# A change to a kernel

A Trainium2 kernel in raw Bass. Each change is traced through the code before it is run; then its result is given, and at the end why.

## The inputs

From the reference program:

~~~python
kernel_name = 'mk_vit_tower_d1_tok_img1024_r4_3a5fec'
~~~

The reference program's inputs, by name, type and shape:

~~~text
x: float32 [32, 3, 96, 96]
L0_tok_W_lin: float32 [256, 768]
L0_tok_b_lin: float32 [256]
L0_tok_class_token: float32 [1, 1, 256]
L0_tok_position_embeddings: float32 [1, 37, 256]
L0_attn_Wq: float32 [256, 256]
L0_attn_Wk: float32 [256, 256]
L0_attn_Wv: float32 [256, 256]
L0_attn_Wc: float32 [256, 256]
L0_ffn_w1: float32 [1024, 256]
L0_ffn_conv_w: float32 [1024, 1, 3]
L0_ffn_conv_b: float32 [1024]
L0_ffn_w2: float32 [256, 1024]
~~~

## The kernel

This version passes the check below. Parts that the changes do not touch are left out, as marked.

~~~python
import concourse.bass as bass
from concourse import mybir
from contextlib import ExitStack
def vit_tower(nc: bass.Bass, x, w_lin, b_lin, cls, pos, wq, wk, wv, wc, w1, conv_w, conv_b, w2, out):
    fp32 = mybir.dt.float32
    fp32r = mybir.dt.float32r
    bf16 = mybir.dt.bfloat16
    ALU = mybir.AluOpType
    ACT = mybir.ActivationFunctionType
    AX = mybir.AxisListType
    P = 128
    B, C, H, W = x.shape
    D, F = w_lin.shape
    HID = w1.shape[0]
    PS = 16
    HP, WP = H // PS, W // PS
    L = HP * WP + 1
    KF = F // P
    KD = D // P
    KH = HID // P
    HB = 16
    NHALF = B // HB
    TI = P // L
    SIZES = [8, 9, 9, 6]
    assert sum(SIZES) == B
    G = len(SIZES)
    FIRST = [sum(SIZES[:g]) for g in range(G)]
    T = [n * L for n in SIZES]
    TILES = [[(i * L, min(TI, n - i) * L) for i in range(0, n, TI)] for n in SIZES]
    NT = [len(tiles) for tiles in TILES]
    DONE = [sum(NT[:g]) for g in range(G + 1)]
    TM, NTM = max(T), max(NT)
    R = TI * L
    EPS_LN, EPS_K, EPS_Q = 1e-5, 1e-6, 1e-5
    ROUND = 1.5 * 2.0 ** 23
    QMAX = 127.0
    BANK = 512
    NPAIR = 4
    BY_POOL = (1, 3)
    def tiles(name, g):
        return [(name + "01", g)] + [(name + "2", g)] * (NT[g] > 2)
# ... lines 42 to 56 stand in the diff
    pair_of = {key: n % NPAIR for n, key in enumerate(ring)}
    before = {key: ring[n - NPAIR] for n, key in enumerate(ring) if n >= NPAIR}
    with ExitStack() as ctx:
        def sb(name, shape, dt=fp32):
            return ctx.enter_context(nc.sbuf_tensor(name, shape, dt))
        def channels(name, k, dt=fp32, at=None, pitch=None):
            flat = sb(name, [P, k * TM], dt)[:, :] if at is None else at.bitcast(dt)
            if pitch:
                return lambda g: flat[:, :k * pitch].rearrange("p (k t) -> p k t", k=k)[:, :, :T[g]]
            return lambda g: flat[:, :k * T[g]].rearrange("p (k t) -> p k t", k=k)
        def sem(name):
            return ctx.enter_context(nc.semaphore(name))
        x_flat = sb("x_flat", [P, C * PS * W])
        x_sb = x_flat[:HB * HP, :].rearrange("p (c m) -> p c m", c=C)
# ... lines 71 to 77 stand in the diff
        w2T = sb("w2T", [P, KH, D], bf16)
        cw_sb = sb("cw_sb", [P, KH, 3])
        cb_sb = sb("cb_sb", [P, KH])
        pos_sb = sb("pos_sb", [R, D])
        add_sb = sb("add_sb", [R, D])
# ... lines 83 to 89 stand in the diff
        busy = sb("busy", [P, 2 * P], bf16)
        wabs = sb("wabs", [P, 2])
        wmean = sb("wmean", [P, 2])
        wscale = sb("wscale", [P, 2])
        wstep = sb("wstep", [P, 2])
        xT = sb("xT", [P, KF, B * L])
        h1 = sb("h1", [R, 2, NTM, D])
        h2_all = sb("h2", [P, 3, NTM, D])
        h2 = h2_all[:R]
        o_sb = sb("o_sb", [R, 2, NTM, D])
        stats = sb("stats", [R, NTM, 6])
        mv = sb("mv", [R, NTM, 2])
        var1 = sb("var1", [R, NTM])
        nmean1 = sb("nmean1", [R, NTM])
# ... lines 104 to 112 stand in the diff
        tq = channels("tq", KD)
        o_t = channels("o_t", KD, fp32, x_flat[:, KD * TM:2 * KD * TM])
        stats2 = sb("stats2", [R, NTM, 6])
        mv2 = sb("mv2", [R, NTM, 2])
        var2 = sb("var2", [R, NTM])
        nmean2 = sb("nmean2", [R, NTM])
        rstd2 = sb("rstd2", [R, NTM])
        cen = sb("cen", [R, NTM, D])
        cmax = sb("cmax", [R, NTM])
        amax1 = sb("amax1", [R, NTM])
        step1 = sb("step1", [R, NTM])
        inv1 = sb("inv1", [R, NTM])
        fac1 = sb("fac1", [R, NTM])
        qr = sb("qr", [R, NTM, D])
        xq = sb("xq", [R, NTM, D])
        even = [t + t % 2 for t in T]
        xq_parts = [sb(name, [P, KD * max(even)], fp32r) for name in ("xq_hi", "xq_lo")]
        hi_padded, lo_padded = (
            lambda g, flat=flat: flat[:, :KD * even[g]].rearrange("p (k t) -> p k t", k=KD) for flat in xq_parts)
        xq_hi, xq_lo = (lambda g, part=part: part(g)[:, :, :T[g]] for part in (hi_padded, lo_padded))
        y_flat = sb("y", [P, KH * TM])
# ... lines 134 to 140 stand in the diff
        step2 = sb("step2", [R, 2, NTM])
        s_rep = sb("s_rep", [R, NTM, P])
        s_row = sb("s_row", [P, TM])
        z_flat = sb("z", [P, KH * TM])
        z = channels("z", KH, fp32, z_flat[:, :], TM)
        w1_sb = z_flat[:, :KH * D]
        w2_sb = y_flat[:, :KD * HID]
        q2 = channels("q2", KH, bf16, pitch=TM)
        spare = xT[:, :, :].rearrange("p k t -> p (k t)")
        last = [spare[:, i * KH * TM:(i + 1) * KH * TM] for i in range(2)] + [spare[:, 2 * KH * TM:2 * KH * TM + KH * TM // 2]]
        act_of, z_of, q2_of = ([buf(g) for g in range(G - 1)] + [channels("", KH, dt, at)(G - 1)] for buf, dt, at in (
            (act_h, fp32, last[0]), (z, fp32, last[1]), (q2, bf16, last[2])))
        pairs = [ctx.enter_context(nc.psum_tensor(f"pair{i}", [P, 2, BANK], fp32)) for i in range(NPAIR)]
        def pair(key):
            return pairs[pair_of[key]]
        x_in = [[sem(f"x_in{h}_{c}") for c in range(C)] for h in range(NHALF)]
# ... lines 157 to 175 stand in the diff
        qr_ok, xq_ok, hi_ok, lo_ok = (sem(n) for n in ("qr_ok", "xq_ok", "hi_ok", "lo_ok"))
        tap1_ok, tap0_ok, conv_ok, silu_ok, hmax_ok, am2_ok, amc2_ok, inv2_ok, step2_ok, rep_ok, row_ok = (
            sem(n) for n in ("tap1_ok", "tap0_ok", "conv_ok", "silu_ok", "hmax_ok", "am2_ok", "amc2_ok", "inv2_ok",
                             "step2_ok", "rep_ok", "row_ok"))
        z_ok, q2_ok, out_ok, mv_init = sem("z_ok"), sem("q2_ok"), sem("out_ok"), sem("mv_init")
        nm1_ok = sem("nm1_ok")
        xTv_ok = sem("xTv_ok")
        busy_ok = sem("busy_ok")
        tap2_ok, tap2_added, zv_ok, regrouped, gate_ok, hmaxh_ok, down_ok, last_ok = (
            sem(n) for n in (
            "tap2_ok", "tap2_added", "zv_ok", "regrouped", "gate_ok", "hmaxh_ok", "down_ok", "last_ok"))
        def roots1(g):
            return DONE[2] + g - 1
        def emptied(key):
            what, n = key[0], (key[1] if len(key) > 1 else 0)
            two, all_ = DONE[n] + min(2, NT[n]), DONE[n + 1]
# ... lines 192 to 198 stand in the diff
                "f2_01": (down_ok, two), "f2_2": (down_ok, all_),
            }[what]
        def by_pool(f, i):
            return i in BY_POOL and (f, i) < (G - 2, 1)
        def own_taps(f, i):
# ... lines 204 to 206 left out
        x_v = x.rearrange("b c (hp p) w -> c b hp (p w)", p=PS)
        xT_v = xT[:, :, :].rearrange("p k (b l) -> p k b l", l=L)
# ... lines 209 to 211 left out
        def _(sp):
            def load_x(half):
                for c in range(C):
                    if half >= 1:
                        sp.wait_ge(patches_ok, (half - 1) * C + c + 1)
# ... lines 217 to 224 stand in the diff
            sp.dma_start(wc_sb[:, :, :], wc.rearrange("(k p) e -> p k e", p=P)).then_inc(wc_in, 16)
            sp.dma_start(cw_sb[:, :, :], conv_w.rearrange("(p j) o k -> p j (o k)", j=KH)).then_inc(conv_in, 16)
            sp.dma_start(cb_sb[:, :], conv_b.rearrange("(p j) -> p j", j=KH)).then_inc(conv_in, 16)
            load_x(1)
            for f in range(G):
                start = FIRST[f] * L
                for j, (t0, n) in enumerate(TILES[f]):
                    if f < G - 1:
                        sp.wait_ge(out_ok, DONE[f] + j + 1)
                    else:
                        sp.wait_ge(last_ok, j + 1)
                    wide = n - n % 16 if n % 16 <= 10 else 96
                    sp.dma_start(out_v[start + t0:start + t0 + wide, :],
                                 o_sb[:wide, f % 2, j, :]).then_inc(stored[f % 2], 16)
                    sp.dma_start(out_v[start + t0 + wide:start + t0 + n, :],
                                 o_sb[wide:n, f % 2, j, :]).then_inc(stored[f % 2], 16)
            for par in range(2):
                sp.wait_ge(stored[par], 32 * sum(NT[par::2]))
        @block.gpsimd
        def _(pool):
            nc.gpsimd.memset(ident[:, :], 0.0).then_inc(ident_z, 1)
            pool.wait_ge(ident_z, 1)
            nc.gpsimd.affine_select(out=ident[:, :], in_=ident[:, :], compare_op=ALU.not_equal, fill=1.0, base=0,
                                    pattern=[[-1, P]], channel_multiplier=1).then_inc(ident_ok, 1)
            nc.gpsimd.memset(xT_v[:, :, :, 0], 0.0).then_inc(xT_zero, 1)
            pool.wait_ge(ident_ok, 1)
            nc.gpsimd.tensor_copy(ident_b[:, :], ident[:, :]).then_inc(identb_ok, 1)
# ... lines 252 to 260 stand in the diff
            nc.gpsimd.tensor_tensor(pos_sb[:, :], pos_sb[:, :], add_sb[:, :], ALU.add).then_inc(pos_ok, 1)
            def inv_root_tile(g, j):
                pool.wait_ge(var1_ok, DONE[g] + j + 1)
                nc.gpsimd.tensor_tensor(rstd1[:, j:j + 1], var1[:, j:j + 1], minus_half[:R, j:j + 1],
                                        ALU.pow).then_inc(rstd1_ok, 1)
            def normalise_tile(g, j):
                n = TILES[g][j][1]
                pool.wait_ge(nm1_ok, 1)
                pool.wait_ge(rstd1_ok, DONE[g] + j + 1)
                nc.gpsimd.tensor_scalar(hn[:n, j, :], h1[:n, g % 2, j, :], nmean1[:n, j:j + 1], rstd1[:n, j:j + 1],
                                        ALU.add, ALU.mult).then_inc(hn_ok, 1)
            def inv_root(var, rstd, var_ok, rstd_ok, g):
                pool.wait_ge(var_ok, roots1(g) if var is var1 else g + 1)
                nc.gpsimd.tensor_tensor(rstd[:, :], var[:, :], minus_half[:R, :], ALU.pow).then_inc(rstd_ok, 1)
            def regroup(half):
                for c in range(C):
                    pool.wait_ge(x_in[half][c], 16)
                    pool.wait_ge(x_ps, (half - 1) * KF + (c + 1) * KF // C)
                    nc.gpsimd.tensor_scalar(x_r[:, c, :, :].rearrange("r w (p q) -> r w p q", q=PS),
                                            x_sb[:, c, :].rearrange("r (p w q) -> r w p q", p=PS, q=PS), 1.0, 1.0,
                                            ALU.mult, ALU.mult).then_inc(regrouped, 1)
            def normalise(g):
                if g >= 1:
                    pool.wait_ge(hnT_ps, g)
                pool.wait_ge(rstd1_ok, roots1(g))
                for j, (t0, n) in enumerate(TILES[g]):
                    nc.gpsimd.tensor_scalar(hn[:n, j, :], h1[:n, g % 2, j, :], nmean1[:n, j:j + 1],
                                            rstd1[:n, j:j + 1], ALU.add, ALU.mult).then_inc(hn_ok, 1)
            def centre(g):
                if g >= 1:
                    pool.wait_ge(qr_ok, DONE[g])
# ... lines 292 to 364 left out
        def _(pe):
            def take(key):
                if key in before:
                    pe.wait_ge(*emptied(before[key]))
                    if before[key][0] == "x":
                        pe.wait_ge(xTv_ok, before[key][1] * KF + before[key][2] + 1)
                return pair(key)
# ... lines 372 to 374 left out
            def transpose_lin():
# ... lines 376 to 379 left out
                for n in range(2):
                    ps = take(("lin", n))
                    for k in range(4 * n, min(4 * n + 4, KF)):
                        for d in range(KD):
                            at = (k % 2) * D + d * P
                            last = nc.tensor.transpose(ps[:, (k % 4) // 2, at:at + P], lin_sb[:, d, k * P:(k + 1) * P],
                                                       ident[:, :])
                    last.then_inc(lin_ps, 1)
            def transpose_x(half):
                for k in range(KF):
                    c, f0 = k // 2, (k % 2) * P
                    ps = take(("x", half, k))
                    if half == 0 and k % 2 == 0:
                        keep_busy(ps, (18, 8, 12)[c])
                    pe.wait_ge(regrouped if half else patches_ok, c + 1)
                    n = HB * HP
                    for wp in range(WP):
                        at = (wp % 3) * n
                        last = nc.tensor.transpose(ps[:, wp // 3, at:at + n], x_r[:, c, wp, f0:f0 + P], ident[:n, :n])
                    last.then_inc(x_ps, 1)
            def embed(g, j):
                t0, n = TILES[g][j]
# ... lines 402 to 404 left out
                for copied in (xT_ok, xTv_ok):
                    pe.wait_ge(copied, KF * ((FIRST[g] + (t0 + n) // L - 1) // HB + 1))
                for k in range(KF):
                    last = nc.tensor.matmul(ps[:n, j % 2, :D], xT[:, k, FIRST[g] * L + t0:FIRST[g] * L + t0 + n], linT[:, k, :],
                                            start=(k == 0), stop=(k == KF - 1))
                last.then_inc(emb_ps, 1)
            def to_channels(g, key, src, src_ok, signal):
                ps = take((key, g))
                for j, (t0, n) in enumerate(TILES[g]):
                    pe.wait_ge(src_ok, DONE[g] + j + 1)
# ... lines 415 to 428 stand in the diff
                    if j != 1:
                        ps = take(("wc01" if j == 0 else "wc2", g))
                    for d in range(KD):
                        last = nc.tensor.matmul(ps[:n, j % 2, :D], o_t(g)[:, d, t0:t0 + n], wc_sb[:, d, :],
                                                start=(d == 0), stop=(d == KD - 1))
                    last.then_inc(wc_ps, 1)
            def ffn_up(f, i):
# ... lines 436 to 438 left out
                ps = take(("f1", f, i))
                for b in range(2):
                    n = 0
                    for part in (hi_padded, lo_padded):
                        for d in range(KD):
                            last = nc.tensor.matmul(ps[:, b, :even[f]], w1T[:, d, 2 * i + b, :], part(f)[:, d, :],
                                                    start=(n == 0), stop=(n == 2 * KD - 1))
                            n += 1
                last.then_inc(f1_ps, 1)
            def ffn_max(f):
                pe.wait_ge(hmax_ok, f + 1)
                ps = take(("scale", f))
                for j, (t0, n) in enumerate(TILES[f]):
                    last = nc.tensor.transpose(ps[:n, 0, j * P:(j + 1) * P], hmax[:, t0:t0 + n], ident[:, :])
                last.then_inc(max_ps, 1)
            def ffn_row(f):
                pe.wait_ge(rep_ok, f + 1)
                ps = pair(("scale", f))
                for j, (t0, n) in enumerate(TILES[f]):
                    last = nc.tensor.transpose(ps[:, 1, t0:t0 + n], s_rep[:n, j, :], ident[:n, :n])
                last.then_inc(row_ps, 1)
# ... lines 460 to 462 left out
            def down_chunks(f, banks, k0, k1):
                for k in range(k0, k1):
                    pe.wait_ge(q2_ok, KH // 2 * f + k // 2 + 1)
                    for ps, (t0, n) in banks:
                        last = nc.tensor.matmul(ps[:n, :D], q2_of[f][:, k, t0:t0 + n], w2T[:, k, :],
# ... lines 468 to 477 left out
            def weight_sum():
                pe.wait_ge(wabs_ok, 2)
                pe.wait_ge(ones_ok, 1)
                ps = take(("wsum",))
                nc.tensor.matmul(ps[:, 0, 0:2], ones[:, :], wabs[:, :], start=True, stop=True).then_inc(wsum_ps, 1)
            def transpose_up_weights():
                pe.wait_ge(identb_ok, 1)
                pe.wait_ge(w1q_ok, 1)
                ps = take(("w1T",))[:, :, :].bitcast(bf16)
                for d in range(KD):
                    for k in range(KH):
                        last = nc.tensor.transpose(ps[:, d, k * P:(k + 1) * P], w1q[:, k, d * P:(d + 1) * P],
                                                   ident_b[:, :])
                last.then_inc(w1T_ps, 1)
            def transpose_down_weights():
# ... lines 493 to 495 left out
                for k in range(KH):
                    for d in range(KD):
                        at = (k % 4) * D + d * P
                        last = nc.tensor.transpose(ps[:, k // 4, at:at + P], w2v[:, d, k, :], ident_b[:, :])
                last.then_inc(w2T_ps, 1)
            transpose_lin()
            transpose_x(0)
            pe.wait_ge(lin_ok, 2)
            for j in range(NT[0]):
                embed(0, j)
            embed(1, 0)
            weight_sum()
# ... lines 508 to 520 stand in the diff
                    to_channels(f, "xqT", xq, xq_ok, xqT_ps)
                if 0 < g < G - 1:
                    embed(g + 1, 1)
                if g == 1:
# ... lines 525 to 532 stand in the diff
                    ffn_row(e)
                if f >= 0:
                    for i in range(KH // 2 - 1):
                        ffn_up(f, i)
                if g == 0:
                    transpose_up_weights()
                    pe.wait_ge(wc_in, 16)
                attn_out(g)
                if f >= 0:
                    ffn_up(f, KH // 2 - 1)
                if g == G - 1:
# ... lines 544 to 550 stand in the diff
            ffn_max(G - 2)
            ffn_row(G - 2)
            ffn_max(G - 1)
            banks = down_banks(G - 2)
            down_chunks(G - 2, banks, 0, 3)
# ... lines 556 to 559 left out
        def _(act):
            for i in range(TI):
                act.dma_start(pos_sb[i * L + 1:(i + 1) * L, :], pos[0, 1:, :]).then_inc(pos_in, 16)
                act.dma_start(add_sb[i * L + 1:(i + 1) * L, :],
                              b_lin.unsqueeze(0).to_broadcast([L - 1, D])).then_inc(bias_in, 16)
            act.dma_start(pos_sb[0:(TI - 1) * L + 1:L, :], pos[0, 0:1, :].to_broadcast([TI, D])).then_inc(cls_in, 16)
            act.dma_start(add_sb[0:(TI - 1) * L + 1:L, :], cls[0].to_broadcast([TI, D])).then_inc(cls_in, 16)
            act.wait_ge(ones_ok, 1)
            nc.scalar.activation(warm[:, :], ones[:, 0:1], ACT.Exp)
            act.wait_ge(xT_zero, 1)
            for n in range(2):
# ... lines 571 to 573 left out
                nc.scalar.copy(linT[:, k0:k1, :].rearrange("p (b k) d -> p b (k d)", b=nb),
                               pair(("lin", n))[:, :nb, :]).then_inc(lin_ok, 1)
            def collect_x(half):
                for k in range(KF):
                    act.wait_ge(x_ps, half * KF + k + 1)
                    n = HB * HP
                    dst = xT_v[:, k, half * HB:(half + 1) * HB, 1:].rearrange("p b (hp wp) -> p wp b hp", wp=WP)
                    nc.scalar.copy(dst[:, :3], pair(("x", half, k))[:, 0, :3 * n].rearrange(
                        "p (w b h) -> p w b h", w=3, b=HB)).then_inc(xT_ok, 1)
            def evacuate(key, ps_ready, count, dst, done):
# ... lines 584 to 593 stand in the diff
                    act.wait_ge(o_ok, g)
                nc.scalar.activation(tq(g), pair(("q", g))[:, :, :T[g]], ACT.Tanh, scale=0.5).then_inc(tq_ok, 1)
            def scale_tokens(g):
                act.wait_ge(fac1_ok, g + 1)
                if g >= 1:
                    act.wait_ge(xq_ok, DONE[g])
                for j, (t0, n) in enumerate(TILES[g]):
                    nc.scalar.activation(qr[:n, j, :], cen[:n, j, :], ACT.Identity, bias=round_sb[:n, :],
                                         scale=fac1[:n, j:j + 1]).then_inc(qr_ok, 1)
            def conv_middle(f, i):
                act.wait_ge(f1_ps, f * (KH // 2) + i + 1)
                if f >= 1:
                    act.wait_ge(silu_ok, (f - 1) * (KH // 2) + i + 1)
                for b in range(2):
                    k = 2 * i + b
                    nc.scalar.activation(y(f)[:, k, :], pair(("f1", f, i))[:, b, :T[f]], ACT.Identity, bias=cb_sb[:, k:k + 1],
                                         scale=cw_sb[:, k, 1:2]).then_inc(tap1_ok, 1)
                if by_pool(f, i):
# ... lines 612 to 614 left out
                    for b in range(2):
# ... lines 616 to 618 left out
                        nc.scalar.activation(dst, src, ACT.Copy, scale=cw_sb[:, k, 2:3]).then_inc(tap2_ok, 1)
            def silu(f, i):
                act.wait_ge(conv_ok, f * (KH // 2) + i + 1)
                if by_pool(f, i):
                    act.wait_ge(tap2_added, f * len(BY_POOL) + BY_POOL.index(i) + 1)
# ... lines 624 to 628 left out
            def scale_down(f):
                act.wait_ge(step2_ok, f + 1)
                for j, (t0, n) in enumerate(TILES[f]):
# ... lines 632 to 635 left out
                    nc.scalar.activation(o_sb[:n, f % 2, j, :], ps[:n, j % 2, :D], ACT.Copy,
                                         scale=step2[:n, f % 2, j:j + 1]).then_inc(down_ok, 1)
            def scale_row(f):
                act.wait_ge(inv2_ok, f + 1)
                nc.scalar.copy(s_rep[:, :, :], inv2[:, :].unsqueeze(2).to_broadcast([R, NTM, P])).then_inc(rep_ok, 1)
                act.wait_ge(row_ps, f + 1)
                if f >= 1:
                    act.wait_ge(z_ok, f * (KH // 2))
                nc.scalar.copy(s_row[:, :T[f]], pair(("scale", f))[:, 1, :T[f]]).then_inc(row_ok, 1)
            def weight_sums():
                magnitudes = h2_all[:, :, :, :].rearrange("p a b d -> p (a b d)")[:, :KH * D]
                for n, (w_sb, w_in) in enumerate(((w1_sb, w1_in), (w2_sb, w2_in))):
# ... lines 648 to 650 left out
                    nc.scalar.activation(magnitudes, w_sb[:, :], ACT.Abs, accum_out=wabs[:, n:n + 1]).then_inc(wabs_ok, 1)
            def collect_hi(g):
                act.wait_ge(xqT_ps, g + 1)
                if g >= 1:
                    act.wait_ge(f1_ps, g * (KH // 2))
                nc.scalar.copy(xq_hi(g), pair(("xqT", g))[:, :, :T[g]]).then_inc(hi_ok, 1)
# ... lines 657 to 659 left out
            def keys(g):
                if g >= 1:
                    act.wait_ge(q_ps, g)
                evacuate(("hnT", g), hnT_ps, g + 1, hnT(g), hnT_ok)
                keys_exp(g)
            keys(0)
            act.wait_ge(small_ok, 1)
            act.wait_ge(wscale_ok, 1)
            nc.scalar.activation(w2_sb[:, :], w2_sb[:, :], ACT.Identity, bias=round_sb[:, :],
                                 scale=wscale[:, 1:2]).then_inc(w2r_d, 1)
            for g in range(G):
# ... lines 671 to 679 stand in the diff
                if f >= 0:
                    collect_hi(f)
                if g == 1:
                    act.wait_ge(w2T_ps, 1)
                    nc.scalar.copy(w2T[:, :, :].rearrange("p (a b) d -> p a (b d)", a=2),
                                   pair(("w2T",))[:, :, :].bitcast(bf16)).then_inc(w2T_ok, 1)
# ... lines 686 to 715 left out
        def _(dve):
            def regroup(c):
                dve.wait_ge(x_in[0][c], 16)
                nc.vector.tensor_copy(x_r[:, c, :, :].rearrange("r w (p q) -> r w p q", q=PS),
                                      x_sb[:, c, :].rearrange("r (p w q) -> r w p q", p=PS, q=PS)).then_inc(
                                          patches_ok, 1)
            def collect_second_bank(half, k0, k1):
                n = HB * HP
                for k in range(k0, k1):
                    dve.wait_ge(x_ps, half * KF + k + 1)
                    dst = xT_v[:, k, half * HB:(half + 1) * HB, 1:].rearrange("p b (hp wp) -> p wp b hp", wp=WP)
                    nc.vector.tensor_copy(dst[:, 3:6], pair(("x", half, k))[:, 1, :3 * n].rearrange(
                        "p (w b h) -> p w b h", w=3, b=HB)).then_inc(xTv_ok, 1)
            def embed_add(g, j):
                    t0, n = TILES[g][j]
                    if g >= 2:
                        dve.wait_ge(h2_ok, DONE[g - 1])
                    dve.wait_ge(emb_ps, DONE[g] + j + 1)
                    ps = pair(("emb01" if j < 2 else "emb2", g))
                    nc.vector.tensor_tensor(h1[:n, g % 2, j, :], ps[:n, j % 2, :D], pos_sb[:n, :], ALU.add).then_inc(h1_ok, 1)
            def moments(g, src, src_ok, st, mvv, nmean, var, st_ok, mv_ok, var_ok):
                for j, (t0, n) in enumerate(TILES[g]):
                    dve.wait_ge(src_ok, DONE[g] + j + 1)
                    nc.vector.bn_stats(st[:n, j, :], src[:n, g % src.shape[1], j, :]).then_inc(st_ok, 1)
                for j, (t0, n) in enumerate(TILES[g]):
                    dve.wait_ge(st_ok, DONE[g] + j + 1)
                    nc.vector.bn_aggr(mvv[:n, j, :], st[:n, j, :]).then_inc(mv_ok, 1)
                dve.wait_ge(mv_ok, DONE[g + 1])
# ... lines 744 to 767 stand in the diff
                if g >= 1:
                    dve.wait_ge(wc_ps, DONE[g])
                nc.vector.tensor_tensor(o_t(g), mix(g), krec(g), ALU.mult).then_inc(o_ok, 1)
            def residual(g):
                if g >= 3:
                    dve.wait_ge(out_ok, DONE[g - 2])
                for j, (t0, n) in enumerate(TILES[g]):
                    dve.wait_ge(wc_ps, DONE[g] + j + 1)
                    ps = pair(("wc01" if j < 2 else "wc2", g))
                    nc.vector.scalar_tensor_tensor(h2[:n, g % 3, j, :], ps[:n, j % 2, :D], 0.5, h1[:n, g % 2, j, :], ALU.mult,
                                                   ALU.add).then_inc(h2_ok, 1)
            def token_scales(g):
                for j, (t0, n) in enumerate(TILES[g]):
                    dve.wait_ge(cen_ok, DONE[g] + j + 1)
# ... lines 782 to 784 left out
                dve.wait_ge(cmax_ok, DONE[g + 1])
                if g >= 1:
                    dve.wait_ge(xq_ok, DONE[g])
                nc.vector.tensor_tensor(amax1[:, :], cmax[:, :], rstd2[:, :], ALU.mult).then_inc(am1_ok, 1)
                dve.wait_ge(am1_ok, g + 1)
                nc.vector.tensor_scalar(step1[:, :], amax1[:, :], EPS_Q, 1.0 / QMAX, ALU.max, ALU.mult).then_inc(amc1_ok, 1)
                dve.wait_ge(amc1_ok, g + 1)
                nc.vector.reciprocal(inv1[:, :], step1[:, :]).then_inc(inv1_ok, 1)
                dve.wait_ge(inv1_ok, g + 1)
                nc.vector.tensor_tensor(fac1[:, :], inv1[:, :], rstd2[:, :], ALU.mult)
                nc.vector.tensor_scalar(step1[:, :], step1[:, :], wmean[:R, 0:1], None, ALU.mult).then_inc(fac1_ok, 1)
# ... lines 796 to 799 left out
            def conv_sides(f, i):
# ... lines 801 to 804 left out
                for b in range(2):
                    k, v = 2 * i + b, ps[:, b, :T[f]].rearrange("p (i l) -> p i l", l=L)
                    dve.wait_ge(tap1_ok, f * KH + k + 1)
                    last = nc.vector.scalar_tensor_tensor(yv[:, k, :, 1:], v[:, :, :L - 1], cw_sb[:, k, 0:1],
# ... lines 809 to 811 left out
                if not by_pool(f, i):
                    done = own_taps(f, i)
                    for b in range(2):
                        k, v = 2 * i + b, ps[:, b, :T[f]].rearrange("p (i l) -> p i l", l=L)
                        dve.wait_ge(tap0_ok, done + b + 1)
                        last = nc.vector.scalar_tensor_tensor(yv[:, k, :, :L - 1], v[:, :, 1:], cw_sb[:, k, 2:3],
# ... lines 818 to 834 left out
            def hidden_scales(f):
                dve.wait_ge(max_ps, f + 1)
                ps = pair(("scale", f))
                for j, (t0, n) in enumerate(TILES[f]):
                    last = nc.vector.tensor_reduce(amax2[:n, j:j + 1], ps[:n, 0, j * P:(j + 1) * P], AX.X, ALU.max)
# ... lines 840 to 845 left out
            def quantise_hidden(f, i0=0, i1=KH // 2):
                for i in range(by_dve(f)):
                    dve.wait_ge(row_ok, f + 1)
                    nc.vector.tensor_tensor(z_of[f][:, 2 * i:2 * i + 2, :], act_of[f][:, 2 * i:2 * i + 2, :],
                                            s_row[:, :T[f]].unsqueeze(1).to_broadcast([P, 2, T[f]]),
                                            ALU.mult).then_inc(zv_ok, 1)
                for i in range(i0, i1):
# ... lines 853 to 856 left out
                    if 1 <= f < G - 1:
                        dve.wait_ge(f2_ps, DONE[f])
                    nc.vector.tensor_scalar(q2_of[f][:, 2 * i:2 * i + 2, :], z_of[f][:, 2 * i:2 * i + 2, :], ROUND, ROUND, ALU.add,
                                            ALU.subtract).then_inc(q2_ok, 1)
            def finish_last():
                f = G - 1
                dve.wait_ge(step2_ok, G)
                for j, (t0, n) in enumerate(TILES[f]):
                    dve.wait_ge(f2_ps, DONE[f] + j + 1)
                    if f >= 2:
                        dve.wait_ge(stored[f % 2], 32 * sum(NT[f % 2:f:2]))
                    ps = pair(("f2_01" if j < 2 else "f2_2", f))
                    nc.vector.scalar_tensor_tensor(o_sb[:n, f % 2, j, :], ps[:n, j % 2, :D], step2[:n, f % 2, j:j + 1],
                                                   h2[:n, f % 3, j, :], ALU.mult, ALU.add).then_inc(last_ok, 1)
            nc.vector.memset(busy[:, :], 1.0).then_inc(busy_ok, 1)
            regroup(0)
            regroup(1)
            dve.wait_ge(xT_zero, 1)
            collect_second_bank(0, 0, 4)
            regroup(2)
# ... lines 877 to 882 stand in the diff
            dve.wait_ge(mv_init, 1)
            def first_moments(g):
                moments(g, h1, h1_ok, stats, mv, nmean1, var1, st1_ok, mv1_ok, var1_ok)
            def second_moments(g):
                moments(g, h2, h2_ok, stats2, mv2, nmean2, var2, st2_ok, mv2_ok, var2_ok)
            def round_up_weights():
                dve.wait_ge(wscale_ok, 1)
                nc.vector.tensor_scalar(w1_sb[:, :], w1_sb[:, :], wscale[:, 0:1], ROUND, ALU.mult,
                                        ALU.add).then_inc(w1r_d, 1)
                dve.wait_ge(w1r_d, 1)
                nc.vector.tensor_scalar(w1_sb[:, :], w1_sb[:, :], -ROUND, 1.0, ALU.add, ALU.min).then_inc(w1r_d, 1)
# ... lines 894 to 897 left out
            def clip_down_weights():
                dve.wait_ge(w2r_d, 1)
                nc.vector.tensor_scalar(w2_sb[:, :], w2_sb[:, :], -ROUND, 1.0, ALU.add, ALU.min).then_inc(w2r_d, 1)
# ... lines 901 to 903 left out
            def tile_moments(g, j):
# ... lines 905 to 911 left out
                nc.vector.tensor_scalar(var1[:, j:j + 1], mv[:, j, 1:2], EPS_LN, None, ALU.add).then_inc(var1_ok, 1)
            def tile_normalise(g, j):
                n = TILES[g][j][1]
                if g >= 1:
                    dve.wait_ge(hnT_ps, g)
                dve.wait_ge(rstd1_ok, DONE[g] + j + 1)
                nc.vector.tensor_scalar(hn[:n, j, :], h1[:n, g % 2, j, :], mv[:n, j, 0:1], rstd1[:n, j:j + 1],
                                        ALU.subtract, ALU.mult).then_inc(hn_ok, 1)
            dve.wait_ge(pos_ok, 1)
# ... lines 921 to 924 left out
            nc.vector.tensor_scalar(wmean[:, :], pair(("wsum",))[:, 0, 0:2], 1.0 / (HID * D), 1e-5, ALU.mult,
                                    ALU.max).then_inc(wmean_d, 1)
            dve.wait_ge(wmean_d, 1)
            nc.vector.reciprocal(wscale[:, :], wmean[:, :]).then_inc(wscale_ok, 1)
            tile_moments(1, 0)
            tile_moments(1, 1)
            tile_normalise(1, 0)
            tile_normalise(1, 1)
            round_up_weights()
            for g in range(G):
                f, e = g - 1, g - 2
# ... lines 936 to 948 stand in the diff
                    hidden_scales(e)
                if f >= 0:
                    collect_lo(f)
                keys_reciprocal(g, 1)
                if 0 < g < G - 1:
# ... lines 954 to 959 left out
                if g == 0:
                    tile_moments(1, 2)
                    nc.vector.tensor_scalar(nmean1[:, 2:3], mv[:, 2, 0:1], -1.0, None, ALU.mult).then_inc(nm1_ok, 1)
# ... lines 963 to 1017 left out
~~~

## The check

Each version is built for the chip and then run in the instruction-level simulator with its race detector on. The run must end, and the outputs must be finite and agree with the reference within bounds. A version can fail by a data race, a semaphore race, a deadlock, NaN or inf, wrong values, a read of memory that it has not written, or a refusal by the build. The simulator fills memory that was never written with NaN and refuses most reads of bytes that still belong to an earlier tile.

## Change 1, to the kernel above

~~~diff
--- before.py
+++ after.py
@@ -42,15 +42,15 @@
     def step_uses(g):
         f, e = g - 1, g - 2
         up, down, nxt = f >= 0, e >= 0, g + 1 < G
-        use = [("v", g)] + (tiles("f2_", g - 3) if g >= 3 else []) + [("q", g)]
+        use = [("x", 1, k) for k in range(KF)] * (g == 0) + [("q", g)] + (tiles("f2_", g - 3) if g >= 3 else []) + [("kvs", g), ("ks", g)]
         use += [("emb01", g + 1)] * (nxt and g > 0) + [("xqT", f)] * up + [("w2T",)] * (g == 1)
-        use += [("scale", e)] * down + [("x", 1, k) for k in range(KF)] * (g == 0)
+        use += [("scale", e)] * down
         use += [("emb2", g + 1)] * (nxt and NT[min(g + 1, G - 1)] > 2)
         use += [("w1T",)] * (g == 0) + [("f1", f, i) for i in range(KH // 2 - 1)] * up + tiles("wc", g)
         use += [("f1", f, KH // 2 - 1)] * up + (tiles("f2_", e) if g == G - 1 else [])
-        return use + [("hnT", g + 1), ("k", g + 1)] * nxt
+        return use + ([("hnT", g + 1)] + tiles("kv", g + 1) if nxt else [])
     ring = [("lin", 0), ("lin", 1)] + [("x", 0, k) for k in range(KF)]
-    ring += tiles("emb", 0) + [("emb01", 1), ("wsum",), ("hnT", 0), ("k", 0)]
+    ring += tiles("emb", 0) + [("emb01", 1), ("wsum",), ("hnT", 0)] + tiles("kv", 0)
     ring += [u for g in range(G) for u in step_uses(g)]
     ring += [("xqT", G - 1)] + [("f1", G - 1, i) for i in range(KH // 2)]
     ring += [("scale", G - 2), ("scale", G - 1)] + tiles("f2_", G - 2) + tiles("f2_", G - 1)
@@ -71,7 +71,8 @@
         x_r = sb("x_r", [HB * HP, C, WP, PS * PS])
         lin_sb = sb("lin_sb", [P, KD, F])
         linT = sb("linT", [P, KF, D])
-        wq_sb, wk_sb, wv_sb, wc_sb = (sb(n, [P, KD, D]) for n in ("wq_sb", "wk_sb", "wv_sb", "wc_sb"))
+        wq_sb, wc_sb = (sb(n, [P, KD, D]) for n in ("wq_sb", "wc_sb"))
+        wkv_sb = sb("wkv_sb", [P, KD, 2, D])
         w1q = sb("w1q", [P, KH, D], bf16)
         w2q = sb("w2q", [P, KD, HID], bf16)
         w1T = sb("w1T", [P, KD, KH, P], fp32r)
@@ -83,7 +84,7 @@
         ident = sb("ident", [P, P])
         ident_b = sb("ident_b", [P, P], bf16)
         ones = sb("ones", [P, P])
-        image_start = sb("image_start", [P, KD * TM])
+        upto = sb("upto", [R + 1, R])
         minus_half = sb("minus_half", [P, NTM])
         round_sb = sb("round_sb", [P, 1])
         warm = sb("warm", [P, 1])
@@ -104,9 +105,7 @@
         rstd1 = sb("rstd1", [R, NTM])
         hn = sb("hn", [R, NTM, D])
         hnT = channels("hnT", KD)
-        k_sb = channels("k_sb", KD)
-        kv_sb = channels("kv_sb", KD)
-        ksum = channels("ksum", KD)
+        kkv = sb("kkv", [R + 1, 2, NTM, 2, D])
         kvsum = channels("kvsum", KD)
         krec = channels("krec", KD)
         mix = channels("mix", KD, fp32, x_flat[:, :KD * TM])
@@ -134,7 +133,7 @@
         y = channels("y", KH, fp32, y_flat[:, :], TM)
         act_h = channels("act_h", KH, fp32, x_flat[:, 2 * KD * TM:(2 * KD + KH) * TM], TM)
         hmax = sb("hmax", [P, TM])
-        hmax_a = kv_sb(SIZES.index(max(SIZES)))[:, 0, :]
+        hmax_a = sb("hmax_a", [P, TM])
         amax2 = sb("amax2", [R, NTM])
         amc2 = sb("amc2", [R, NTM])
         inv2 = sb("inv2", [R, NTM])
@@ -157,19 +156,20 @@
         lin_in, attn_w_in, wc_in, w1_in, w2_in, conv_in = (sem(n) for n in (
             "lin_in", "attn_w_in", "wc_in", "w1_in", "w2_in", "conv_in"))
         pos_in, bias_in, cls_in, stored = sem("pos_in"), sem("bias_in"), sem("cls_in"), [sem("stored0"), sem("stored1")]
-        ident_z, ident_ok, identb_ok, ones_ok, start_z, start_ok, xT_zero, small_ok, pos_ok = (sem(n) for n in (
-            "ident_z", "ident_ok", "identb_ok", "ones_ok", "start_z", "start_ok", "xT_zero", "small_ok", "pos_ok"))
+        ident_z, ident_ok, identb_ok, ones_ok, upto_z, upto_ok, kkv_z, xT_zero, small_ok, pos_ok = (sem(n) for n in (
+            "ident_z", "ident_ok", "identb_ok", "ones_ok", "upto_z", "upto_ok", "kkv_z", "xT_zero", "small_ok",
+            "pos_ok"))
         lin_ps, lin_ok, wabs_ok, wsum_ps, wmean_d, wscale_ok = (sem(n) for n in (
             "lin_ps", "lin_ok", "wabs_ok", "wsum_ps", "wmean_d", "wscale_ok"))
         w1r_d, w2r_d, w1q_ok, w2q_ok, w1T_ps, w1T_ok, w2T_ps, w2T_ok = (sem(n) for n in (
             "w1r_d", "w2r_d", "w1q_ok", "w2q_ok", "w1T_ps", "w1T_ok", "w2T_ps", "w2T_ok"))
-        x_ps, emb_ps, hnT_ps, k_ps, v_ps, q_ps, wc_ps, xqT_ps, f1_ps, max_ps, row_ps, f2_ps = (sem(n) for n in (
-            "x_ps", "emb_ps", "hnT_ps", "k_ps", "v_ps", "q_ps", "wc_ps", "xqT_ps", "f1_ps", "max_ps", "row_ps",
+        x_ps, emb_ps, hnT_ps, kv_ps, ks_ps, kvs_ps, q_ps, wc_ps, xqT_ps, f1_ps, max_ps, row_ps, f2_ps = (sem(n) for n in (
+            "x_ps", "emb_ps", "hnT_ps", "kv_ps", "ks_ps", "kvs_ps", "q_ps", "wc_ps", "xqT_ps", "f1_ps", "max_ps", "row_ps",
             "f2_ps"))
         patches_ok, xT_ok, h1_ok, st1_ok, mv1_ok, var1_ok, rstd1_ok, hn_ok, hnT_ok = (sem(n) for n in (
             "patches_ok", "xT_ok", "h1_ok", "st1_ok", "mv1_ok", "var1_ok", "rstd1_ok", "hn_ok", "hnT_ok"))
-        k_ok, kv_ok, keps_ok, ksum_ok, kvsum_ok, krec_ok, mix_ok, tq_ok, o_ok = (sem(n) for n in (
-            "k_ok", "kv_ok", "keps_ok", "ksum_ok", "kvsum_ok", "krec_ok", "mix_ok", "tq_ok", "o_ok"))
+        k_ok, kv_ok, kvsum_ok, krec_ok, mix_ok, tq_ok, o_ok = (sem(n) for n in (
+            "k_ok", "kv_ok", "kvsum_ok", "krec_ok", "mix_ok", "tq_ok", "o_ok"))
         h2_ok, st2_ok, mv2_ok, var2_ok, rstd2_ok, cen_ok, cmax_ok, am1_ok, amc1_ok, inv1_ok, fac1_ok = (
             sem(n) for n in ("h2_ok", "st2_ok", "mv2_ok", "var2_ok", "rstd2_ok", "cen_ok", "cmax_ok", "am1_ok",
                              "amc1_ok", "inv1_ok", "fac1_ok"))
@@ -192,7 +192,7 @@
             return {
                 "lin": (lin_ok, n + 1), "x": (xT_ok, n * KF + key[-1] + 1 if what == "x" else 0),
                 "emb01": (h1_ok, two), "emb2": (h1_ok, all_), "hnT": (hnT_ok, n + 1),
-                "k": (k_ok, n + 1), "v": (kv_ok, n + 1), "q": (tq_ok, n + 1),
+                "kv01": (kv_ok, two), "kv2": (kv_ok, all_), "ks": (krec_ok, KD * (n + 1)), "kvs": (kvsum_ok, n + 1), "q": (tq_ok, n + 1),
                 "wc01": (h2_ok, two), "wc2": (h2_ok, all_), "xqT": (lo_ok, n + 1),
                 "wsum": (wmean_d, 1), "w1T": (w1T_ok, 1), "w2T": (w2T_ok, 1),
                 "f1": (conv_ok, n * (KH // 2) + key[-1] + 1 if what == "f1" else 0), "scale": (row_ok, n + 1),
@@ -217,8 +217,8 @@
                     sp.dma_start(x_sb[:, c, :], x_v[c, half * HB:(half + 1) * HB]).then_inc(x_in[half][c], 16)
             sp.dma_start(lin_sb[:, :, :], w_lin.rearrange("(k p) f -> p k f", p=P)).then_inc(lin_in, 16)
             load_x(0)
-            for w_sb, w in ((wk_sb, wk), (wv_sb, wv), (wq_sb, wq)):
-                sp.dma_start(w_sb[:, :, :], w.rearrange("(k p) e -> p k e", p=P)).then_inc(attn_w_in, 16)
+            for w_sb, w in ((wkv_sb[:, :, 0, :], wk), (wkv_sb[:, :, 1, :], wv), (wq_sb[:, :, :], wq)):
+                sp.dma_start(w_sb, w.rearrange("(k p) e -> p k e", p=P)).then_inc(attn_w_in, 16)
             sp.dma_start(w1_sb[:, :], w1.rearrange("(p j) d -> p (j d)", j=KH)).then_inc(w1_in, 16)
             sp.dma_start(w2_sb[:, :].rearrange("p (k h) -> p k h", k=KD),
                          w2.rearrange("(k p) h -> p k h", p=P)).then_inc(w2_in, 16)
@@ -252,9 +252,16 @@
             nc.gpsimd.memset(ones[:, :], 1.0).then_inc(ones_ok, 1)
             nc.gpsimd.memset(round_sb[:, :], ROUND)
             nc.gpsimd.memset(minus_half[:, :], -0.5).then_inc(small_ok, 1)
-            nc.gpsimd.memset(image_start[:, :], 1.0).then_inc(start_z, 1)
-            pool.wait_ge(start_z, 1)
-            nc.gpsimd.memset(image_start[:, :].rearrange("p (i l) -> p i l", l=L)[:, :, 0], 0.0).then_inc(start_ok, 1)
+            nc.gpsimd.memset(upto[:, :], 1.0).then_inc(upto_z, 1)
+            pool.wait_ge(upto_z, 1)
+            nc.gpsimd.affine_select(out=upto[:, :], in_=upto[:, :], compare_op=ALU.is_ge, fill=0.0, base=0,
+                                    pattern=[[1, R]], channel_multiplier=-1).then_inc(upto_z, 1)
+            pool.wait_ge(upto_z, 2)
+            nc.gpsimd.affine_select(out=upto[:, :], in_=upto[:, :], compare_op=ALU.is_ge, fill=0.0, base=0,
+                                    pattern=[[-L, TI], [0, L]], channel_multiplier=1).then_inc(upto_z, 1)
+            pool.wait_ge(upto_z, 3)
+            nc.gpsimd.affine_select(out=upto[:, :], in_=upto[:, :], compare_op=ALU.not_equal, fill=1.0, base=-R,
+                                    pattern=[[0, R]], channel_multiplier=1).then_inc(upto_ok, 1)
             pool.wait_ge(pos_in, 16 * TI)
             pool.wait_ge(bias_in, 16 * TI)
             pool.wait_ge(cls_in, 32)
@@ -415,14 +422,33 @@
                     for d in range(KD):
                         last = nc.tensor.transpose(ps[:, d, t0:t0 + n], src[:n, j, d * P:(d + 1) * P], ident[:n, :n])
                 last.then_inc(signal, 1)
-            def project(g, key, w_sb, signal):
-                ps = take((key, g))
+            def queries(g):
+                ps = take(("q", g))
                 pe.wait_ge(hnT_ok, g + 1)
                 for e in range(KD):
                     for d in range(KD):
-                        last = nc.tensor.matmul(ps[:, e, :T[g]], w_sb[:, d, e * P:(e + 1) * P], hnT(g)[:, d, :],
+                        last = nc.tensor.matmul(ps[:, e, :T[g]], wq_sb[:, d, e * P:(e + 1) * P], hnT(g)[:, d, :],
                                                 start=(d == 0), stop=(d == KD - 1))
-                last.then_inc(signal, 1)
+                last.then_inc(q_ps, 1)
+            def keys_values(g):
+                pe.wait_ge(hnT_ok, g + 1)
+                for j, (t0, n) in enumerate(TILES[g]):
+                    if j != 1:
+                        ps = take(("kv01" if j == 0 else "kv2", g))
+                    for d in range(KD):
+                        last = nc.tensor.matmul(ps[:n, j % 2, :], hnT(g)[:, d, t0:t0 + n],
+                                                wkv_sb[:, d, :, :].rearrange("p a e -> p (a e)"),
+                                                start=(d == 0), stop=(d == KD - 1))
+                    last.then_inc(kv_ps, 1)
+            def running_sums(g):
+                for a, key, src_ok, signal in ((1, "kvs", kv_ok, kvs_ps), (0, "ks", k_ok, ks_ps)):
+                    ps = take((key, g))
+                    for j, (t0, n) in enumerate(TILES[g]):
+                        pe.wait_ge(src_ok, DONE[g] + j + 1)
+                        for e in range(KD):
+                            last = nc.tensor.matmul(ps[:, e, t0:t0 + n], kkv[:, g % 2, j, a, e * P:(e + 1) * P], upto[:, :n],
+                                                    start=True, stop=True)
+                    last.then_inc(signal, 1)
             def attn_out(g):
                 pe.wait_ge(o_ok, g + 1)
                 for j, (t0, n) in enumerate(TILES[g]):
@@ -508,13 +534,17 @@
             embed(1, 1)
             pe.wait_ge(attn_w_in, 48)
             to_channels(0, "hnT", hn, hn_ok, hnT_ps)
-            project(0, "k", wk_sb, k_ps)
+            pe.wait_ge(upto_ok, 1)
+            pe.wait_ge(kkv_z, 2)
+            keys_values(0)
             for g in range(G):
                 f, e = g - 1, g - 2
-                project(g, "v", wv_sb, v_ps)
+                if g == 0:
+                    transpose_x(1)
+                queries(g)
                 if g >= 3:
                     ffn_down(g - 3)
-                project(g, "q", wq_sb, q_ps)
+                running_sums(g)
                 if 0 < g < G - 1:
                     embed(g + 1, 0)
                 if f >= 0:
@@ -525,8 +555,6 @@
                     transpose_down_weights()
                 if e >= 0:
                     ffn_max(e)
-                if g == 0:
-                    transpose_x(1)
                 if g + 1 < G and NT[g + 1] > 2:
                     embed(g + 1, 2)
                 if e >= 0:
@@ -544,7 +572,7 @@
                     ffn_down(e)
                 if g + 1 < G:
                     to_channels(g + 1, "hnT", hn, hn_ok, hnT_ps)
-                    project(g + 1, "k", wk_sb, k_ps)
+                    keys_values(g + 1)
             to_channels(G - 1, "xqT", xq, xq_ok, xqT_ps)
             for i in range(KH // 2):
                 ffn_up(G - 1, i)
@@ -584,10 +612,19 @@
                 act.wait_ge(ps_ready, count)
                 nc.scalar.copy(dst, pair(key)[:, :, :T[key[1]]]).then_inc(done, 1)
             def keys_exp(g):
-                act.wait_ge(k_ps, g + 1)
-                if g >= 1:
-                    act.wait_ge(ksum_ok, g)
-                nc.scalar.activation(k_sb(g), pair(("k", g))[:, :, :T[g]], ACT.Exp).then_inc(k_ok, 1)
+                if g == 0:
+                    act.wait_ge(kkv_z, 2)
+                if g >= 2:
+                    act.wait_ge(kvs_ps, g - 1)
+                for j, (t0, n) in enumerate(TILES[g]):
+                    act.wait_ge(kv_ps, DONE[g] + j + 1)
+                    nc.scalar.activation(kkv[:n, g % 2, j, 0, :], pair(("kv01" if j < 2 else "kv2", g))[:n, j % 2, :D],
+                                         ACT.Exp).then_inc(k_ok, 1)
+            def collect_sums(g):
+                act.wait_ge(kvs_ps, g + 1)
+                if g >= 1:
+                    act.wait_ge(mix_ok, g)
+                nc.scalar.copy(kvsum(g), pair(("kvs", g))[:, :, :T[g]]).then_inc(kvsum_ok, 1)
             def query_tanh(g):
                 act.wait_ge(q_ps, g + 1)
                 if g >= 1:
@@ -671,9 +708,11 @@
                 f, e = g - 1, g - 2
                 if f >= 0:
                     scale_tokens(f)
-                query_tanh(g)
                 if g == 0:
                     collect_x(1)
+                query_tanh(g)
+                collect_sums(g)
+                if g == 0:
                     act.wait_ge(w1T_ps, 1)
                     nc.scalar.copy(w1T[:, :, :, :].rearrange("p d k c -> p d (k c)"),
                                    pair(("w1T",))[:, :, :].bitcast(bf16)).then_inc(w1T_ok, 1)
@@ -744,24 +783,13 @@
                 nc.vector.tensor_scalar(nmean[:, :], mvv[:, :, 0], -1.0, None, ALU.mult)
                 nc.vector.tensor_scalar(var[:, :], mvv[:, :, 1], EPS_LN, None, ALU.add).then_inc(var_ok, 1)
             def key_values(g):
-                dve.wait_ge(v_ps, g + 1)
-                dve.wait_ge(k_ok, g + 1)
-                nc.vector.tensor_tensor(kv_sb(g), pair(("v", g))[:, :, :T[g]], k_sb(g), ALU.mult).then_inc(kv_ok, 1)
-                first = k_sb(g).rearrange("p d (i l) -> p d i l", l=L)[:, :, :, 0]
-                dve.wait_ge(kv_ok, g + 1)
-                nc.vector.tensor_scalar(first, first, EPS_K, None, ALU.add).then_inc(keps_ok, 1)
-            def running_sums(g):
-                dve.wait_ge(start_ok, 1)
-                dve.wait_ge(keps_ok, g + 1)
-                nc.vector.tensor_tensor_scan(ksum(g).rearrange("p d t -> p (d t)"), image_start[:, :KD * T[g]],
-                                             k_sb(g).rearrange("p d t -> p (d t)"), 0.0, ALU.mult,
-                                             ALU.add).then_inc(ksum_ok, 1)
-                nc.vector.tensor_tensor_scan(kvsum(g).rearrange("p d t -> p (d t)"), image_start[:, :KD * T[g]],
-                                             kv_sb(g).rearrange("p d t -> p (d t)"), 0.0, ALU.mult,
-                                             ALU.add).then_inc(kvsum_ok, 1)
+                for j, (t0, n) in enumerate(TILES[g]):
+                    dve.wait_ge(k_ok, DONE[g] + j + 1)
+                    nc.vector.tensor_tensor(kkv[:n, g % 2, j, 1, :], pair(("kv01" if j < 2 else "kv2", g))[:n, j % 2, D:],
+                                            kkv[:n, g % 2, j, 0, :], ALU.mult).then_inc(kv_ok, 1)
             def keys_reciprocal(g, d):
-                dve.wait_ge(ksum_ok, g + 1)
-                nc.vector.reciprocal(krec(g)[:, d, :], ksum(g)[:, d, :]).then_inc(krec_ok, 1)
+                dve.wait_ge(ks_ps, g + 1)
+                nc.vector.reciprocal(krec(g)[:, d, :], pair(("ks", g))[:, d, :T[g]]).then_inc(krec_ok, 1)
             def running_mean(g):
                 dve.wait_ge(krec_ok, KD * (g + 1))
                 dve.wait_ge(mix_ok, g + 1)
@@ -877,6 +905,9 @@
             collect_second_bank(0, 4, KF)
             for flat in xq_parts:
                 nc.vector.memset(flat[:, :].bitcast(fp32), 0.0)
+            nc.vector.memset(kkv[:, :, :, :, :], 0.0).then_inc(kkv_z, 1)
+            dve.wait_ge(kkv_z, 1)
+            nc.vector.memset(kkv[R + 1 - PS:, :, :, 0, :], EPS_K).then_inc(kkv_z, 1)
             for t in (mv, mv2, cmax, amax2):
                 last = nc.vector.memset(t[:, :, :] if len(t.shape) == 3 else t[:, :], 1.0)
             last.then_inc(mv_init, 1)
@@ -936,13 +967,13 @@
                 if f >= 0:
                     token_scales(f)
                 key_values(g)
-                running_sums(g)
                 if g == 0:
                     collect_second_bank(1, 0, KF)
+                keys_reciprocal(g, 0)
+                if g == 0:
                     clip_up_weights()
                 if e >= 0:
                     hidden_max(e)
-                keys_reciprocal(g, 0)
                 if 0 < g < G - 1:
                     embed_add(g + 1, 0)
                 if e >= 0:
~~~

### Trace

**1. Hunks.**
- `step_uses`/`ring`: x(1,k) move first; "k","v" become "kv01","kv2","kvs","ks".
- Buffers: `wkv_sb` replaces wk/wv; `upto` replaces `image_start`; `kkv` replaces `k_sb`, `kv_sb`, `ksum`; `hmax_a` gets its own bytes.
- Semaphores: `kv_ps`, `ks_ps`, `kvs_ps`, `upto_z`, `upto_ok`, `kkv_z`; `k_ok` and `kv_ok` count tiles.
- `emptied`: new rows. DMA: weights into `wkv_sb`. Pool: builds `upto`.
- PE: `queries`, `keys_values`, `running_sums`; `transpose_x(1)` first in g=0.
- ACT: `keys_exp` per tile, `collect_sums`, `collect_x(1)` earlier.
- DVE: `kkv` memsets, tiled `key_values`, reciprocal from PSUM, reordering.

**2. Shapes.** The index bounds fit HP=WP=6, L=37, TI=3, R=111, D=256, KD=2, KF=6, KH=8. NT=[3,3,3,2], DONE=[0,3,6,9,11], TM=333. A kv output is 2·256=512 fp32, exactly one bank. `R + 1 - PS` = 96, a quadrant start, so the EPS memset covers partitions 96..111.

**3. Mask values.** The first select keeps t-p>=0. The second keeps p-37·image(t)>=0. The third sets row 111 to 1. Column t therefore sums its own image's rows up to t, plus row 111. Does the short tile (n=74) pick up rows 74..110? There t<p, so the weights are 0, and those rows hold finite memset or older values. Row 111 holds EPS_K for a=0 and 0 for a=1, matching the old code, which added EPS after kv was formed. `pool.wait_ge(upto_z, …)` separates the passes.

**4. First reads of `kkv`.** The full memset gives kkv_z=1, DVE waits, and the EPS memset gives 2. ACT waits `kkv_z, 2` at g=0 and PE waits the same. DVE writes the value half after `k_ok`. No row is unwritten.

**5. Reuse of `kkv`.** `keys_exp(2)` overwrites slot 0, last read by ks(0), yet waits only `kvs_ps, 1`, which precedes ks(0). Race? It also waits `kv_ps` >= 7, whose matmul is issued after ks(0). The Trainium skill's TensorE page says MATMULs start and complete in program order, so that count covers ks(0). `key_values(2)` follows through `k_ok`.

**6. Other reuse.** `kvsum` is rewritten after `mix_ok, g`. `krec(g)` is rewritten after `ks_ps, g+1`; PE reached that point past `attn_out(g-1)`, which waited `o_ok`. `hnT(g+1)` waits `q_ps`, and queries are now its last reader.

**7. Operands and banks.** DVE multiplies one PSUM input by one SBUF input. Sums use K=112, M=128, at most 111 columns per write, in disjoint columns with no later accumulation. ACT reads a kv bank before DVE does, through `k_ok`; PE's next tile is in the other bank or pair. ks is read by DVE only and kvs by ACT only.

**8. Ring, g=0.** Indices: wsum 11, hnT0 12, kv01 13, kv2 14, x1 15..20, q0 21, kvs0 22, ks0 23, emb2(1) 24, w1T 25, wc 26..27. x(1,2) needs kv_ok>=2 and x(1,3) needs 3; DVE does `key_values(0)` before `collect_second_bank(1, …)`. x(1,4) needs x(1,0) emptied; ACT now collects x before `query_tanh`. wc2 needs krec_ok>=2. All have earlier producers.

**9. Pool at g=0.** Could Pool form mix(0) before `regroup(1)`, stalling kvsum against transpose_x(1)? `mix` occupies `x_flat[:, :KD * TM]`, where `x_sb` channel 0 lies, so the passing kernel needs the second-half reads finished before mix is written. That rules out the inverted order in a correct base.

**10. Ring, g=1 and g=2.** g=1: q1 31, kvs1 32, ks1 33 (kv_ok>=5), emb01(2) 34 (kv_ok>=6), xqT0 35, w2T 36 (kvsum_ok 2), emb2(2) 37 (krec_ok 4). DVE reaches the second reciprocal after `collect_lo(0)`, and xqT0 precedes emb2(2). g=2: scale0 52 needs kvsum_ok 3; f1(1,0) 53 needs krec_ok 6, after hidden_scales(0) and collect_lo(1), both fed earlier. No cycle.

**11. Ring, g=3.** q3 61, f2_01(0) 62, f2_2(0) 63, kvs3 64, ks3 65, xqT2 66, scale1 67. xqT2 now needs `down_ok` >= 2, where its predecessor used to be v3. ACT runs `collect_hi(2)`, which waits `xqT_ps, 3`, and the printed start of the iteration has no `scale_down(0)` before it. If that call follows collect_hi(2), PE and ACT wait on each other; if it ends the previous iteration, after keys(3), it does not. The call is in left-out lines, so this stays open.

**12. DVE at g=3.** `keys_reciprocal(3, 0)` now waits behind PE's ffn_down(0), which needs q2_ok for f=0. The old order had hidden_scales(1) waiting `max_ps, 2`, which is also behind ffn_down(0), and no quantise is printed between. Quantise(0) is therefore earlier; closed.

**13. Space.** Removed: 2664+3·2664=10656 bytes per partition. Added: 444+12288+1332=14064. Growth is 3408. The printed tensors total roughly 206,000 bytes against about 212,800, leaving more than 5 KiB.

**14. Weighing.** Values, first reads, buffer reuse, banks and space close on printed lines. The riskiest new access is keys_exp(2) over slot 0, closed by `act.wait_ge(kv_ps, DONE[g] + j + 1)`. The one live threat is a deadlock at xqT(2), dependent on the unprinted place of scale_down(0). With no printed line completing that cycle, the forecast is a pass with substantial doubt.

Verdict before the run: it passes the check (chance of passing: 57 in 100).

### Result

The version passed the check.

## Why change 1 passed

A near version deadlocked:

~~~text
DeadlockException: Deadlock detected!
simulate(): machine quiescent with 15 timeline(s) still parked — deadlock:
  Core 0: PE waits for DVE, DVE waits for PE.
  Core 0: PE is stuck at I-553 (EventSemaphore, just before kernel.py:405): krec_ok (Sem166) is 1 and must be >= 2. DVE I-1620 (Reciprocal, kernel.py:791) would add 1, but comes 4 instructions after I-1612, where DVE is stuck; 6 more instructions would ad
~~~

From that version to this one:

~~~diff
--- before.py
+++ after.py
@@ -43,7 +43,7 @@
         f, e = g - 1, g - 2
         up, down, nxt = f >= 0, e >= 0, g + 1 < G
-        use = [("q", g)] + (tiles("f2_", g - 3) if g >= 3 else []) + [("kvs", g), ("ks", g)]
+        use = [("x", 1, k) for k in range(KF)] * (g == 0) + [("q", g)] + (tiles("f2_", g - 3) if g >= 3 else []) + [("kvs", g), ("ks", g)]
         use += [("emb01", g + 1)] * (nxt and g > 0) + [("xqT", f)] * up + [("w2T",)] * (g == 1)
-        use += [("scale", e)] * down + [("x", 1, k) for k in range(KF)] * (g == 0)
+        use += [("scale", e)] * down
         use += [("emb2", g + 1)] * (nxt and NT[min(g + 1, G - 1)] > 2)
         use += [("w1T",)] * (g == 0) + [("f1", f, i) for i in range(KH // 2 - 1)] * up + tiles("wc", g)
@@ -540,4 +540,6 @@
             for g in range(G):
                 f, e = g - 1, g - 2
+                if g == 0:
+                    transpose_x(1)
                 queries(g)
                 if g >= 3:
@@ -554,6 +556,4 @@
                 if e >= 0:
                     ffn_max(e)
-                if g == 0:
-                    transpose_x(1)
                 if g + 1 < G and NT[g + 1] > 2:
                     embed(g + 1, 2)
@@ -709,8 +709,9 @@
                 if f >= 0:
                     scale_tokens(f)
+                if g == 0:
+                    collect_x(1)
                 query_tanh(g)
                 collect_sums(g)
                 if g == 0:
-                    collect_x(1)
                     act.wait_ge(w1T_ps, 1)
                     nc.scalar.copy(w1T[:, :, :, :].rearrange("p d k c -> p d (k c)"),
@@ -968,8 +969,7 @@
                 key_values(g)
                 if g == 0:
-                    collect_second_bank(1, 0, 2)
+                    collect_second_bank(1, 0, KF)
                 keys_reciprocal(g, 0)
                 if g == 0:
-                    collect_second_bank(1, 2, KF)
                     clip_up_weights()
                 if e >= 0:
~~~

The easiest break is the four-pair ring in step g=0. `take` makes PE wait until the entry four places earlier is emptied.

In the near version `("ks", 0)` is entry 17 and `("x", 1, 3)` entry 21, so that transpose needs `krec_ok` >= 2. DVE gives the second increment in `keys_reciprocal(g, 1)`, after `collect_second_bank(1, 2, KF)`, which waits for `x_ps` of k=3. The message shows this: `krec_ok` is 1, must be >= 2, and the Reciprocal comes after DVE's stuck point. That DVE is stuck on `x_ps` is likely; the message does not name its semaphore.

Here `[("x", 1, k) for k in range(KF)] * (g == 0)` stands first, as entries 15 to 20. They wait on wsum, hnT, kv01, kv2 and then x(1,0) and x(1,1). `key_values(0)` precedes `collect_second_bank(1, 0, KF)` on DVE, so none waits for a reciprocal. `("ks", 0)` is entry 23 and waits for x(1,4). ACT's `collect_x(1)` moved ahead of `query_tanh(g)` to match, since q0 reuses the pair of x(1,2).

The deciding rule comes from the code: no engine may wait for a ring entry while it places the emptying of the entry four places earlier behind that wait.

On a chip. No chip run of this version is shown, and a pass in the simulator leaves that open.

The trace in hindsight. The forecast was right. Step 8 decided it: its indices 15..20, 21, 22, 23 and its waits recount correctly, including wc2 needing `krec_ok` >= 2. Step 9 argued the Pool order from the base kernel's buffer use, and step 12 inferred the place of quantise(0); both rest on left-out lines. Step 11 left open whether `scale_down(0)` comes before `collect_hi(2)`; the recount gives xqT2 entry 66, predecessor f2_01(0) entry 62, `down_ok` >= 2. The pass settles that this cycle does not occur in the simulated kernel, and likewise for the orders guessed in steps 9 and 12.

To carry over. When PSUM uses are reordered in a shared ring, recompute each use's predecessor. Then check, on every engine, that the increment which empties it is not queued behind a wait for the new use.
